# Causal attention layer followed by a group-routed mixture of experts

A Trainium2 kernel in raw Bass, and a series of changes to it. Each change is traced through the code, then its result is given.

The kernel runs each engine as its own instruction stream inside one block, and hand-placed semaphores order every hand-over. The strings START, PAIR, MIDDLE, ROUTE and LAST list work items (norms, projections, scores, transposes, products with V, output projections), and the engines that take part in an item count it through `walk`. Operands are split into a high F32R part and a low remainder, and `three` multiplies them in three passes that accumulate in PSUM. Pool makes the constants and most weight splits, ScalarE copies or exponentiates out of PSUM, VectorE forms the low parts and adds results into `acc`, and the queues move weights and expert rows. Buffers of the routing phase are allocated over the space of the attention buffers, and monotone counts such as `s_pool`, `s_x` and `s_bank_free` tell a waiter which write has landed.

## The inputs

The reference program's inputs, by name, type and shape:

~~~text
L0_attn_x: float32 [2, 1024, 256]
L0_attn_W_K: float32 [16, 128, 256]
L0_attn_W_Q: float32 [16, 128, 256]
L0_attn_W_V: float32 [16, 128, 256]
L0_attn_W_O: float32 [256, 2048]
L0_ffn_router_weight: float32 [32, 256]
L0_ffn_e_score_correction_bias: float32 [32]
L0_ffn_gate_proj: float32 [32, 128, 256]
L0_ffn_up_proj: float32 [32, 128, 256]
L0_ffn_down_proj: float32 [32, 256, 128]
L0_ffn_shared_gate: float32 [256, 256]
L0_ffn_shared_up: float32 [256, 256]
L0_ffn_shared_down: float32 [256, 256]
~~~

## The kernel

This version passes the check below. Parts that the changes do not touch are left out, as marked.

~~~python
import concourse.bass as bass
import numpy as np
from concourse import mybir
from contextlib import ExitStack
F32 = mybir.dt.float32
F32R = mybir.dt.float32r
BF16 = mybir.dt.bfloat16
ALU = mybir.AluOpType
ACT = mybir.ActivationFunctionType
AX = mybir.AxisListType
P = 128
B, S, D = 2, 1024, 256
H, DH = 16, 128
E, I, SI = 32, 128, 256
G, TOPG, TOPK = 8, 4, 8
SCALE = 2.5
EPS = 1e-5
MASKED = -1.0e30
NEVER = -3.0e38
ND = D // P
NT = S // P
NQ = 512
NC = S // NQ
BC = NQ // P
PAIRS = H // 2
EX = E + SI // I
PAIR = """
T0.0 R0.0 R0.1 T0.1 T0.2 X0 R0.2 R0.3 V0.0 T0.3 X1 V0.1 V0.2 T1.0 T1.1 V0.3 X2 R1.0 R1.1 W0.0
W0.1 X3 V1.0 T1.2 T1.3 R1.2 V1.1 V1.2 V1.3 T1.4 T1.5 X4 V1.4 T1.6 T1.7 R1.3 V1.5 X5 V1.6 V1.7 T2.0
T2.1 R2.0 R2.1 W1.0 X6 T2.2 R2.2 R2.3 W1.1 V2.0 T2.3 X7 V2.1 V2.2 T3.0 T3.1 V2.3 X8 T3.2 R3.0 R3.1
W2.0 X9 W2.1 V3.0 T3.3 V3.1 T3.4 V3.2 T3.5 V3.3 V3.4 T3.6 T3.7 R3.2 V3.5 V3.6 V3.7 X10 R3.3 W3.0 W3.1 X11
"""
START = """
N0.0 N0.1 N1.0 N1.1 N0.2 N0.3 Y0.0 Y0.1 N1.2 N1.3 X4 X5 Y1.0 X8 Y1.1 R3.0 X9 R3.1 X6 R3.2 X7
R3.3 X10 X11
"""
MIDDLE = """
T0.0 T0.1 R0.0 R0.1 V0.0 N2.0 N2.1 X0 T0.2 T0.3 R0.2 R0.3 N3.0 V0.1 N2.2 X1 V0.2 N2.3 T1.0 V0.3
T1.1 X2 R1.0 R1.1 W0.0 W0.1 Y2.0 V1.0 T1.2 R1.2 R1.3 V1.1 N3.1 T1.3 X3 T1.4 V1.2 T1.5 V1.3 N3.2
Y2.1 V1.4 T1.6 T1.7 R2.0 V1.5 N3.3 T2.0 Y3.0 V1.6 T2.1 V1.7 T2.2 Y3.1 R2.1 R2.2 W1.0 X4 R2.3 W1.1
# ... lines 41 to 43 left out
ROUTE = """
# ... lines 45 to 50 left out
LAST = """
# ... lines 52 to 56 left out
def items(order):
    return [(w[0], *(int(i) for i in w[1:].split(".")), *([0] * ("." not in w))) for w in order.split()]
PROJ = [(1, "q", 0), (1, "k", 0), (1, "q", 1), (1, "k", 1),
        (0, "q", 0), (0, "k", 0), (0, "q", 1), (0, "k", 1)] + [(None, "v", n) for n in range(NT // 2)]
NX = len(PROJ)
X_OWN = 4
ROWS = 2 * NT
TRS = 2 * (BC + NT)
BANKED = TRS + 2 * 2 * NC
NP = B * PAIRS
STATS, APPLY = 2 * BC + 1, BC + 4
TILES = 96
PT = TILES // 2
WORD = 16
BIG = 16384.0
GU = 2 * ND * I
RING, WC = 8, 2 * GU
PRE, WITH_PRE = 6, 5
PRE_LAST = EX - PRE * WITH_PRE
NEWTON = range(NC, B * NC + 2)
NS = B * NT
NTASK = NS + B * PT
LEAD, DEALT_BEHIND = 4, (26, 34, 42, 50)
NSH = SI // I
TAIL = 36
COMBINE = NT + PT + 6
LAST_ROUTED = NT + B * PT - 1
BY_DVE = 5
BY_PE = NT - BY_DVE
ADDS = NT * TOPK + BY_DVE * TOPK
YQ, XQ, GATHERS = 4, 4, 60
SCATTER_FROM, GATHER_FROM = 15, 15 + NT * TOPK // 2
# ... lines 89 to 97 left out
TASKS = dealt()
def is_rows(g):
    return g < NTASK and TASKS[g][0] == "m"
def routed_at(u):
    return TASKS.index(("m", *divmod(u, PT)))
def step_items(n):
    result = [("A", n + 2, 0)] * (n + 2 < NTASK) + [("E", n + 4, 0)] * is_rows(n + 4)
    return result + [("B", n + 1, 0)] * (n + 1 < NTASK) + [("C", n, 0)]
# ... lines 106 to 131 left out
def woven(order, extra):
    result = list(order)
    for n, item in reversed(list(enumerate(extra))):
        result.insert((n + 1) * len(order) // (len(extra) + 1), item)
    return result
START, PAIR, MIDDLE = items(START), items(PAIR), items(MIDDLE)
ROUTE, LAST = items(ROUTE), items(LAST) + after_attention()
SLOTS = woven(PAIR, [("G", 0, n) for n in range(10)] + [("K", 0, 0), ("Q", 0, 0)])
DISPATCH = woven(PAIR, [("K", 0, n) for n in range(1, 7)] + [("J", 0, 0), ("Z", 0, 0)]
                 + [("K", 0, n) for n in range(7, 19)])
def flat(t):
    return t[:, :, :].rearrange("p a b -> p (a b)")
def walk(order):
    count = {"TW": 0, "V": 0, "XYLMQJZ": 0}
    for kind, k, n in order:
        group = next((g for g in count if kind in g), None)
        yield kind, k, n, count.get(group)
        if group:
            count[group] += 1
def count_of(order, what):
    return next(m for *item, m in walk(order) if tuple(item) == what)
def t_count(k, n):
    return [0, BC, BC + NT, 2 * BC + NT][k] + n
def uses(order):
    return sum(kind in "XYLMQJZ" for kind, _, _ in order)
# ... lines 157 to 165 left out
RUNS = runs()
X_ROUTE, X_SLOTS, X_DISPATCH, X_LAST = RUNS[2][3], RUNS[3][3], RUNS[4][3], RUNS[-1][3]
# ... lines 168 to 178 left out
def pow_count(q):
    return sum(5 if n in NEWTON else 1 for n in range(q))
def apply_count(q):
    return sum(BC if n in NEWTON else APPLY for n in range(q))
def norm_of(order, half):
    return half + B * NC if order in (ROUTE, LAST) else half
def gathered(i):
    return i % NT, i // NT
def scored(k):
    return ((k + 1) // 2) % 2, (k + 1) % 2, k == 3
def width(r):
    return P * (r + 1)
def layer(nc, x, w_a, w_b, w_o, router, bias, experts, out):
    with ExitStack() as ctx:
        build(nc, ctx, x, w_a, w_b, w_o, router, bias, experts, out)
def build(nc, ctx, x, w_a, w_b, w_o, router, bias, experts, out):
    def sb(name, shape, dt=F32, until=ctx):
        return until.enter_context(nc.sbuf_tensor(name, shape, dt))
    def sem(name):
        return ctx.enter_context(nc.semaphore("s_" + name))
    ws = nc.dram_tensor("ws", [EX, P, 2 * GU], F32, kind="Internal").ap()
    xs = [nc.dram_tensor(f"xs_{b}", [TILES * P, D], F32, kind="Internal").ap() for b in range(B)]
# ... lines 201 to 223 left out
    below, thr = sb("below", [P, E, E], BF16), sb("thr", [P, NT])
    tri, ones = sb("tri", [P, P], BF16), sb("ones", [P, P], BF16)
    chosen, seen = sb("chosen", [P, NT, E], BF16), sb("seen", [P, NT + 1, E], BF16)
    slots = [sb(f"slots{b}", [P, NT, TOPK], mybir.dt.int32) for b in range(B)]
    ck = [sb(f"ck{b}", [P, NT, TOPK]) for b in range(B)]
    tiles, base, end = sb("tiles", [P, E]), sb("base", [P, E]), sb("end", [P, E])
    number_int = sb("number_int", [1, TILES], mybir.dt.int32)[:, :]
    number, owner = sb("number", [1, TILES]), sb("owner", [1, TILES])
    need = [sb(f"need{b}", [1, TOPK], mybir.dt.int32) for b in range(B)]
    owners = [sb(f"owners{b}", [1, TILES // WORD], mybir.dt.int32) for b in range(B)]
    bit, gain = sb("bit", [1, TILES]), sb("gain", [1, TILES])
    bits = sb("bits", [1, TILES // WORD])
    ends = [sb(f"ends{b}", [1, E], mybir.dt.int32) for b in range(B)]
    expT_b1, counts_b1 = raw_a[0:E, :], raw_b[:, 0:(NT + 1) * E]
    with ExitStack() as attention:
        prob = [sb(f"prob{c}", [P, BC, NQ * (c + 1)], F32, attention) for c in range(NC)]
        pT_hi = [sb(f"pT_hi{n}", [P, NQ], F32R, attention) for n in range(3)]
        pT_lo = [sb(f"pT_lo{n}", [P, NQ], F32R, attention) for n in range(3)]
        split_to = [sb(f"split_to{n}", [P, 2 * GU + 2 * D], F32R, attention) for n in range(2)]
        raw = [sb(f"raw{n}", [P, GU + D], F32, attention) for n in range(2)]
        v_hi = [sb(f"v_hi{a}", [P, NT, DH], F32R, attention) for a in range(2)]
        v_lo = [sb(f"v_lo{a}", [P, NT, DH], F32R, attention) for a in range(2)]
        v_raw = sb("v_raw", [P, NT, DH], F32, attention)
        q_hi = [sb(f"q_hi{a}", [P, S], F32R, attention) for a in range(2)]
        q_lo = [sb(f"q_lo{a}", [P, S], F32R, attention) for a in range(2)]
        k_hi = [sb(f"k_hi{a}", [P, S], F32R, attention) for a in range(2)]
        k_lo = [sb(f"k_lo{a}", [P, S], F32R, attention) for a in range(2)]
        b_hi, b_lo = [sb(w, [P, 512], F32R, attention) for w in ("b_hi", "b_lo")]
        raw_o = sb("raw_o", [P, 2, D], F32, attention)
        o_hi = [sb(f"o_hi{a}", [P, D], F32R, attention) for a in range(2)]
        o_lo = [sb(f"o_lo{a}", [P, D], F32R, attention) for a in range(2)]
        pL_hi, pL_lo = [sb(w, [P, 2 * P], F32R, attention) for w in ("pL_hi", "pL_lo")]
        z_hi, z_lo = [sb(w, [P, NQ], F32R, attention) for w in ("z_hi", "z_lo")]
    with ExitStack() as routing:
        sb("below_split", [P, 6 * S + 6 * NQ], F32, routing)
        room_b0 = [sb(f"room{n}", [P, S], F32, routing) for n in range(3)]
        counts_b0 = sb("counts", [P, (NT + 1) * E], F32, routing)
        expT_b0 = sb("expT", [E, S], F32, routing)
# ... lines 262 to 290 left out
    ps_s = [ctx.enter_context(nc.psum_tensor(f"ps_s{n}", [P, S], F32)) for n in range(2)]
    ps_t = [ctx.enter_context(nc.psum_tensor(f"ps_t{n}", [P, NQ], F32)) for n in range(2)]
    ps_z = ctx.enter_context(nc.psum_tensor("ps_z", [P, NQ], F32))
    ps_x = ctx.enter_context(nc.psum_tensor("ps_x", [P, NQ], F32))
# ... lines 295 to 301 left out
    s_raw_a, s_raw_b = sem("raw_a"), sem("raw_b")
    s_raw_o = [sem(f"raw_o{a}") for a in range(2)]
    s_stats, s_pow, s_apply = sem("stats"), sem("pow"), sem("apply")
    s_a, s_b, s_v1 = sem("split_a"), sem("split_b"), sem("split_v1")
    s_o = [sem(f"split_o{a}") for a in range(2)]
    s_pool = sem("pool_hi")
    s_scores, s_max, s_exp = sem("scores"), sem("max"), sem("exp")
    s_bank, s_hi, s_bank_free = sem("bank"), sem("pT_hi"), sem("bank_free")
    s_pv = sem("pv")
    s_x, s_x_hi, s_x_free = sem("x"), sem("x_hi"), sem("x_free")
    s_z_hi, s_z_lo = sem("z_hi"), sem("z_lo")
    s_inv = sem("inv_sum")
    s_route, s_seen, s_slots, s_tables = sem("route"), sem("seen"), sem("slots"), sem("tables")
# ... lines 315 to 324 left out
    s_yg, s_acc = [sem(f"yg{n}") for n in range(GATHERS)], sem("acc")
    s_diagonal, s_sum = sem("diagonal"), sem("sum")
    s_need = sem("need")
    s_out = [sem(f"out{b}") for b in range(B)]
    EXP0, BANK0, PV0, X0, O0 = 2, 2, 3, 1, 1
    WS0, YS0 = 16, 16
    CONSTS = 25 + WORD
    X_SCORES = [X0 + x_before + count_of(order, ("M", b, 0)) + 1
                for b, (order, x_before) in enumerate([(ROUTE, X_ROUTE), (LAST, X_LAST)])]
    X_RANKS = [X0 + x_before + count_of(order, ("Q", b, 0)) + 1
               for b, (order, x_before) in enumerate([(SLOTS, X_SLOTS), (LAST, X_LAST)])]
    X_NEED = [X0 + x_before + count_of(order, ("Z", b, 0)) + 1
              for b, (order, x_before) in enumerate([(DISPATCH, X_DISPATCH), (LAST, X_LAST)])]
    X_TOKENS = X0 + X_LAST + count_of(LAST, ("Y", 2 * NC - 1, ND - 1)) + 1
    def done(g):
        what, b, i = TASKS[g]
        return (s_y, 2 * (b * PT + i) + 2) if what == "m" else (s_y_shared, b * NT + i + 1)
    def y_done(b, t):
        return b * TILES + t
    block = ctx.enter_context(nc.Block())
    @block.sync
    def _(sp):
        for n in range(B * NT // 2):
            b, t = divmod(2 * n, NT)
            sp.dma_start(acc[:, 2 * n:2 * n + 2, :],
                         x[b, t * P:(t + 2) * P, :].rearrange("(t p) d -> p t d", p=P))\
                .then_inc(s_load[n], 16)
        sp.dma_start(rw[:, :, :], router).then_inc(s_in, 16)
        sp.dma_start(bias_bc[:, :], bias.partition_broadcast(P)).then_inc(s_in, 16)
        for n in range(2):
            sp.dma_start(raw[n][:, 0:GU], experts[n][:, 0:GU]).then_inc(s_raw[n], 16)
            sp.sem_inc(s_ws[n], WS0)
        sp.wait_ge(s_const, CONSTS)
        def store_split(e, p, k, last):
            sp.wait_ge(s_pre, p * PRE + k + 1)
            sp.dma_start(ws[e], split_to[k % 2][:, 0:2 * GU].bitcast(F32)).then_inc(s_ws[k % 2], 16)
            if not last:
                sp.dma_start(raw[k % 2][:, 0:GU], experts[e + 2][:, 0:GU]).then_inc(s_raw[k % 2], 16)
        def pair(p, now, then, count, fill):
            sp.wait_ge(s_a, 2 * (p + 1))
            if then is not None:
                sp.dma_start(raw_a[:, :], w_a[then]).then_inc(s_raw_a, 16)
            if count:
                store_split(p * PRE, p, 0, False)
# ... lines 369 to 392 left out
        def relay(b, place):
            sp.wait_ge(s_ring[place % RING if b == 0 else (-1 - place) % RING],
                       32 * (place // RING + (1 if b == 0 else E // RING)))
            sp.sem_inc(s_w, 1)
        def load(slot, which):
            sp.dma_start(ring[slot].bitcast(F32), ws[which]).then_inc(s_ring[slot], 16)
            sp.dma_start(ring_down[slot], experts[which][:, GU:]).then_inc(s_ring[slot], 16)
        def until_done(b, e):
            until = sp.value_load(ends[b][0:1, e:e + 1], min_val=0, max_val=TILES)
            sp.wait_ge(s_y, until + y_done(b, 0))
# ... lines 403 to 433 left out
    def _(pool):
# ... lines 435 to 448 left out
        def split(hi, lo, src, count, done):
            pool.tensor_tensor(hi, src, zero[:, 0:1].to_broadcast([P, src.shape[-1]]),
                               ALU.add).then_inc(s_pool, 1)
            pool.wait_ge(s_pool, count + 1)
            pool.tensor_tensor(lo, src, hi.bitcast(F32), ALU.subtract).then_inc(done, 1)
        def power(q):
            pool.wait_ge(s_stats, (q + 1) * STATS)
            k, own = q % 2, pow_count(q)
            pool.tensor_tensor(inv[:, k, :], var[:, k, :],
                               neg_half[:, 0:1].to_broadcast([P, BC]), ALU.pow).then_inc(s_pow, 1)
            if q not in NEWTON:
                return
            pool.wait_ge(s_apply, apply_count(q - 1))
            pool.wait_ge(s_pow, own + 1)
            pool.tensor_tensor(tmp[:, k, :], inv[:, k, :], inv[:, k, :], ALU.mult).then_inc(s_pow, 1)
            pool.wait_ge(s_pow, own + 2)
            pool.tensor_tensor(tmp2[:, k, :], tmp[:, k, :], var[:, k, :], ALU.mult).then_inc(s_pow, 1)
            pool.wait_ge(s_pow, own + 3)
            pool.tensor_scalar(tmp[:, k, :], tmp2[:, k, :], -0.5, 1.5, ALU.mult, ALU.add).then_inc(s_pow, 1)
            pool.wait_ge(s_pow, own + 4)
            pool.tensor_tensor(scale[:, k, :], inv[:, k, :], tmp[:, k, :], ALU.mult).then_inc(s_pow, 1)
        def split_a(count):
            for part in range(2):
                at = slice(part * 512, (part + 1) * 512)
                split(a_hi[:, at], a_lo[:, at], raw_a[:, at], count + part, s_a)
        power(0)
        power(1)
        pool.wait_ge(s_apply, APPLY - BC)
        pool.wait_ge(s_raw_a, 16)
        split_a(0)
        pool.wait_ge(s_raw_b, 16)
        split(b_hi[:, :], b_lo[:, :], raw_b[:, :], 2, s_b)
        pool.wait_ge(s_raw_o[0], 16)
        split(o_hi[0][:, :], o_lo[0][:, :], raw_o[:, 0, :], 3, s_o[0])
        pool.wait_ge(s_in, 32)
        split(flat(rw_hi), flat(rw_lo), flat(rw), 4, s_router)
        pool.memset(pL_hi[:, 0:P].bitcast(F32), 0.0).then_inc(s_const, 1)
        pool.memset(pL_lo[:, 0:P].bitcast(F32), 0.0).then_inc(s_const, 1)
        pool.memset(flat(taken), 0.0).then_inc(s_const, 1)
        pool.memset(ones[:, :], 1.0).then_inc(s_const, 1)
        pool.memset(seen[:, 0, :], 0.0).then_inc(s_const, 1)
        pool.memset(tri[:, :], 1.0).then_inc(s_const, 1)
        pool.memset(below[:, :, :], 1.0).then_inc(s_const, 1)
        pool.memset(earlier[:, :, :], 1.0).then_inc(s_const, 1)
        pool.memset(gain[:, :], 0.0).then_inc(s_const, 1)
        for i in range(WORD):
            pool.memset(bit[:, :].rearrange("p (w i) -> p w i", i=WORD)[:, :, i],
                        float(2 ** (4 + i)) if i else 0.0).then_inc(s_const, 1)
        pool.iota(number_int, pattern=[[1, TILES]], base=0, channel_multiplier=0).then_inc(s_const, 1)
        pool.iota(thr_int, pattern=[[P, NT]], base=0, channel_multiplier=0).then_inc(s_const, 1)
        pool.wait_ge(s_const, 18 + 1 + WORD)
        pool.tensor_copy(number[:, :], number_int).then_inc(s_const, 1)
        pool.tensor_copy(thr[:, 1:], thr_int[:, 1:]).then_inc(s_const, 1)
        pool.memset(thr[:, 0:1], -1.0).then_inc(s_const, 1)
        pool.affine_select(out=tri[:, :], in_=tri[:, :], compare_op=ALU.is_gt, fill=0.0,
                           base=0, pattern=[[1, P]], channel_multiplier=-1).then_inc(s_const, 1)
        pool.affine_select(out=below[:, :, :], in_=below[:, :, :], compare_op=ALU.is_gt, fill=0.0,
                           base=0, pattern=[[1, E], [-1, E]], channel_multiplier=0).then_inc(s_const, 1)
        pool.affine_select(out=earlier[:, :, :], in_=earlier[:, :, :], compare_op=ALU.is_gt, fill=0.0,
                           base=0, pattern=[[1, G], [-1, G]], channel_multiplier=0).then_inc(s_const, 1)
        def split_v1(p, count, x_before):
            pool.wait_ge(s_x_free, x_before + X0)
            pool.wait_ge(s_pv, PV0 + p * TRS)
            split(flat(v_hi[1]), flat(v_lo[1]), flat(v_raw), count, s_v1)
        def split_o1(p, count):
            pool.wait_ge(s_raw_o[1], 16 * p + 16)
            pool.wait_ge(s_bank, p * BANKED + 1)
            split(o_hi[1][:, :], o_lo[1][:, :], raw_o[:, 1, :], count, s_o[1])
        def pre_split(p, k, count):
            pool.wait_ge(s_raw[k % 2], 16 * (PRE // 2 * p + k // 2) + 16)
            pool.wait_ge(s_ws[k % 2], 16 * (PRE // 2 * p + k // 2) + WS0)
            split(split_to[k % 2][:, 0:GU], split_to[k % 2][:, GU:2 * GU], raw[k % 2][:, 0:GU], count, s_pre)
        def scatter(b, i):
            t, k = divmod(i, TOPK)
            pool.indirect_dma_start(
                xs[b], bass.IndirectOffsetOnAxis(ap=slots[b][:, t, k:k + 1], axis=0),
                xn[:, t, :], None).then_inc(s_xs[b], 16)
        def paced_scatters(p, values, done):
            for n, v in enumerate(values):
                pool.wait_ge(s_pv, PV0 + p * TRS + v)
                scatter(0, (p - PAIRS - 3) * 16 + done + n)
        def pair(b, p, order, x_before):
            early = b == 0
            looped = not isinstance(p, int)
            own = PRE if looped and early else PRE_LAST * (not looped and p == WITH_PRE)
            n = (6 + PRE) * p + 5 if own else 6 * p + 5 + EX
            if order is not LAST:
                pool.wait_ge(s_raw_a, 16 * p + 32)
                pool.wait_ge(s_x, x_before)
                split_a(n)
                n += 2
                if order is MIDDLE:
# ... lines 541 to 543 left out
                    power(4)
                    power(5)
                if own:
                    pre_split(p, 0, n)
                    n += 1
            split_v1(p, n, x_before)
            split_o1(p, n + 1)
            n += 2
            for k in range(1, min(own, 3)):
                pre_split(p, k, n)
                n += 1
            if order is LAST:
                return
            dispatching = not early and p >= PAIRS + 3
# ... lines 558 to 567 left out
            pool.wait_ge(s_raw_o[0], 16 * p + 32)
            pool.wait_ge(s_pv, PV0 + p * TRS + t_count(2, 0) + 1)
            split(o_hi[0][:, :], o_lo[0][:, :], raw_o[:, 0, :], n + 1, s_o[0])
            n += 2
# ... lines 572 to 579 left out
        def behind_task(g):
            pool.wait_ge(*done(g))
        def gather(b, i):
            t, k = gathered(i)
            n = (b * NT * TOPK + i) % GATHERS
            pool.indirect_dma_start(
                yg[n], None, xs[b],
                bass.IndirectOffsetOnAxis(ap=slots[b][:, t, k:k + 1], axis=0)).then_inc(s_yg[n], 16)
# ... lines 588 to 605 left out
                        behind_task(GATHER_FROM + i // 2)
                    gather(b, k * NT + t)
    @block.tensor
    def _(pe):
        pe.sem_inc(s_pv, PV0)
        pe.wait_ge(s_const, 8)
        def three(to, w_hi, w_lo, m_hi, m_lo, start, stop, joins=False):
            pe.matmul(to, w_hi, m_hi, start=start, stop=False, skip_group_check=joins)
            pe.matmul(to, w_hi, m_lo, start=False, stop=False, skip_group_check=joins)
            return pe.matmul(to, w_lo, m_hi, start=False, stop=stop, skip_group_check=joins)
        def transpose_xn(q, d, bank):
            for t in range(BC):
                pe.wait_ge(s_apply, apply_count(q + 1) - BC + t + 1)
                last = pe.transpose(bank[:, t * P:(t + 1) * P],
                                    xn[:, q % NC * BC + t, d * P:(d + 1) * P], ident[:, :])
            last.then_inc(s_x, 1)
        def project(b, n, bank, weights):
# ... lines 623 to 626 left out
            else:
                pe.wait_ge(s_a, weights)
                w_hi, w_lo = a_hi, a_lo
            if what == "v":
# ... lines 631 to 644 left out
            last.then_inc(s_x, 1)
        def scores(a, r, row, x_need):
            pe.wait_ge(s_exp, row + EXP0 - 1)
            pe.wait_ge(s_x_free, x_need + X0)
            q = slice(r * P, (r + 1) * P)
# ... lines 650 to 652 left out
            for k0 in range(0, width(r), NQ):
                k1 = max(min(width(r), k0 + NQ), k0 + 2 * P)
                diagonal = k0 <= r * P < k1
                last = three(to[:, k0:k1], q_hi[a][:, q], q_lo[a][:, q], k_hi[a][:, k0:k1],
                             k_lo[a][:, k0:k1], not diagonal, True, diagonal)
            last.then_inc(s_scores, 1)
        def transpose(c, n, bank, use, rows):
            pe.wait_ge(s_bank_free, use + BANK0 - 1)
            pe.wait_ge(s_exp, rows + EXP0)
            for j in range(max(n - c * BC, 0), BC):
                last = pe.transpose(bank[:, j * P:(j + 1) * P], prob[c][:, j, n * P:(n + 1) * P],
                                    ident[:, :])
            last.then_inc(s_bank, 1)
        def times_v(a, c, n, t, t_use):
            pe.wait_ge(s_bank_free, t_use + BANK0 + 1)
            diag = max(n - c * BC, 0)
            if diag == BC - 1:
                m_hi, m_lo, q0 = pL_hi[:, :], pL_lo[:, :], (BC - 2) * P
            else:
                q0 = diag * P
                m_hi, m_lo = pT_hi[t % 3][:, q0:], pT_lo[t % 3][:, q0:]
            three(ps_z[:, q0:], v_hi[a][:, n, :], v_lo[a][:, n, :], m_hi, m_lo, n == 0,
                  n == (c + 1) * BC - 1).then_inc(s_pv, 1)
        def project_out(a, n, bank, use, chunk, weights):
            pe.wait_ge(s_bank_free, use + BANK0 - 1)
            pe.wait_ge(s_z_lo, chunk)
            pe.wait_ge(s_o[a], weights)
            for j in range(2):
                q = slice((2 * n + j) * P, (2 * n + j + 1) * P)
                last = three(bank[:, j * D:(j + 1) * D], z_hi[:, q], z_lo[:, q],
                             o_hi[a][:, :], o_lo[a][:, :], True, True)
            last.then_inc(s_bank, 1)
        def attend(kind, k, n, m, p, order, x_before):
# ... lines 686 to 694 left out
            elif kind == "V":
                if a == 1 and n == 0:
                    pe.wait_ge(s_v1, p + 1)
                times_v(a, c, n, m, p * BANKED + count_of(order, ("T", k, n)))
            elif kind == "W":
                project_out(a, n, ps_t[m % 2], p * BANKED + m, p * 4 + k + 1,
                            p + 1 if a == 0 else p + 1 + O0)
        def logits(b, c, to):
            at = slice(b * S + c * NQ, b * S + (c + 1) * NQ)
            for d in range(ND):
                last = three(to[0:E, :], rw_hi[:, d, :], rw_lo[:, d, :], xT_hi[:, d, at],
                             xT_lo[:, d, at], d == 0, d == ND - 1)
            last.then_inc(s_x, 1)
        def transpose_scores(to, b):
            for t in range(NT):
                last = pe.transpose(to[:, t * E:(t + 1) * E], expT[b][:, t * P:(t + 1) * P],
                                    ident[0:E, 0:E])
            last.then_inc(s_x, 1)
# ... lines 713 to 719 left out
        def turn(to, t, rows):
            pe.transpose(to, t, ident[0:rows, 0:rows]).then_inc(s_x, 1)
# ... lines 722 to 804 left out
        def moe(kind, g):
            if kind == "A":
                gate_up(g)
            elif kind == "B":
                transpose_h(g)
            elif kind == "C":
                down(g)
            elif kind == "E":
                transpose_rows(g)
# ... lines 814 to 863 left out
            if kind == "D":
                add_gathered(g, k)
            else:
                moe(kind, g)
    @block.scalar
    def _(act):
        act.dma_start(raw_a[:, :], w_a[0]).then_inc(s_raw_a, 16)
        act.dma_start(raw_b[:, :], w_b[0]).then_inc(s_raw_b, 16)
        act.dma_start(raw_o[:, 0, :], w_o[0]).then_inc(s_raw_o[0], 16)
        act.sem_inc(s_exp, EXP0)
        def xn_high(half, d, bank, use):
            act.wait_ge(s_x, use + 1)
            act.activation(xT_hi[:, d, half * NQ:(half + 1) * NQ], bank[:, :],
                           ACT.Copy).then_inc(s_x_hi, 1)
        def project(n, bank, use):
            a, what, part = PROJ[n]
            act.wait_ge(s_x, use + 1)
            if what == "v":
                src = bank[:, :].rearrange("p (t a h) -> p a t h", t=2, a=2)
                t = slice(2 * part, 2 * part + 2)
                act.activation(v_raw[:, t, :], src[:, 1], ACT.Copy)
                act.activation(v_hi[0][:, t, :], src[:, 0], ACT.Copy).then_inc(s_x_hi, 1)
            elif what == "q":
                act.activation(q_hi[a][:, part * NQ:(part + 1) * NQ], bank[:, :], ACT.Copy,
                               scale=DH ** -0.5).then_inc(s_x_hi, 1)
            else:
                act.activation(k_hi[a][:, part * NQ:(part + 1) * NQ], bank[:, :],
                               ACT.Copy).then_inc(s_x_hi, 1)
        def exponentials(r, row):
            act.wait_ge(s_max, row + 1)
            c, j = r // BC, r % BC
            act.activation(prob[c][:, j, 0:width(r)], ps_s[r % 2][:, 0:width(r)], ACT.Exp,
                           bias=neg_max[:, r:r + 1],
                           accum_out=row_sum[:, c, j:j + 1]).then_inc(s_exp, 1)
        def attend(kind, k, n, m, p):
            c = k % 2
# ... lines 900 to 902 left out
                exponentials(r, (p + 1) * ROWS + r if is_next else p * ROWS + na * NT + r)
            elif kind == "T":
                t = t_count(k, n)
                act.wait_ge(s_bank, p * BANKED + m + 1)
                act.wait_ge(s_pv, p * TRS + t + PV0 - 2)
                j = max(n - c * BC, 0)
                to = pL_hi[:, P:] if j == BC - 1 else pT_hi[t % 3][:, j * P:]
                act.activation(to, ps_t[m % 2][:, j * P:], ACT.Copy).then_inc(s_hi, 1)
            elif kind == "V" and n == (c + 1) * BC - 1:
                act.wait_ge(s_pv, p * TRS + m + PV0 + 1)
                act.activation(z_hi[:, :], ps_z[:, :], ACT.Copy).then_inc(s_z_hi, 1)
        def load_rows(q):
            b, i = divmod(q, PT // 2)
            if i == 0:
                act.wait_ge(s_xs[b], 16 * NT * TOPK)
            act.dma_start(xq[q % XQ], xs[b][i * NQ:(i + 1) * NQ, :].rearrange("(t p) d -> p t d", p=P))\
                .then_inc(s_xq[q % XQ], 16)
        def rows_due(u):
            q = u // 2 + XQ
            if u % 2 == 0 or q >= B * PT // 2 or PT // 2 <= q < PT // 2 + XQ - 2:
                return []
            return range(PT // 2, q + 1) if q == PT // 2 + XQ - 2 else [q]
        def store_rows(q):
            b, i = divmod(q, PT // 2)
            act.wait_ge(s_y_out, 2 * q + 2)
            act.dma_start(xs[b][i * NQ:(i + 1) * NQ, :].rearrange("(t p) d -> p t d", p=P),
                          yq[q % YQ].rearrange("p (t d) -> p t d", d=D)).then_inc(s_ys[q % YQ], 16)
        def moe(kind, g):
            what, b, i = TASKS[g]
            u = b * PT + i
            if kind == "A":
                act.wait_ge(s_gu, g + 1)
                act.activation(sg[g % 2].rearrange("p (j i) -> p j i", j=2),
                               ps_gu[g % 2].rearrange("p (j m i) -> p j m i", j=2, m=2)[:, :, 0],
                               ACT.Silu).then_inc(s_silu, 1)
                if g == 0:
                    for q in range(XQ):
                        load_rows(q)
            elif kind == "B":
                act.wait_ge(s_hT, g + 1)
                if g >= 2:
                    act.wait_ge(*done(g - 2))
                act.activation(hT[g % 2], ps_hT, ACT.Copy).then_inc(s_hT_out, 1)
                if g >= 2 and g - 2 != LAST_ROUTED and is_rows(g - 2) and TASKS[g - 2][2] % 2:
                    store_rows((TASKS[g - 2][1] * PT + TASKS[g - 2][2]) // 2)
            elif kind == "C" and what == "m":
                act.wait_ge(*done(g))
                q = u // 2
                if q >= YQ and u % 2 == 0:
                    act.wait_ge(s_ys[q % YQ], YS0 + 16 * (q // YQ))
                act.activation(yq[q % YQ][:, u % 2 * NQ:(u % 2 + 1) * NQ], ps_y[g % 2],
                               ACT.Copy).then_inc(s_y_out, 1)
                if g == LAST_ROUTED:
                    store_rows(u // 2)
            elif kind == "E":
                act.wait_ge(s_xT, u + 1)
                act.wait_ge(s_gu, 1 if u < 2 else routed_at(u - 2) + 1)
                act.activation(xs_hi[u % 2], ps_xT[u % 2], ACT.Copy).then_inc(s_xs_hi, 1)
                for q in rows_due(u):
                    load_rows(q)
        for kind, k, n, m in walk(START):
            bank = [ps_x, ps_z][(m or 0) % 2]
            if kind == "Y":
                xn_high(k, n, bank, m)
            elif kind == "X":
                project(k, bank, m)
            elif kind == "R":
                exponentials(n, n)
        def pair(_, p, order, x_before):
            for kind, k, n, m in walk(order):
# ... lines 973 to 980 left out
                elif kind == "M":
                    act.wait_ge(s_x, x_before + m + 1)
                    act.activation(flat(score), ps_x[:, 0:NT * E], ACT.Copy).then_inc(s_x_hi, 1)
                elif kind == "Q":
                    act.wait_ge(s_x, x_before + m + 1)
                    act.activation(counts[k], ps_x[:, 0:(NT + 1) * E], ACT.Copy).then_inc(s_x_hi, 1)
                elif kind == "J":
                    act.wait_ge(s_x, x_before + m + 1)
# ... lines 989 to 1007 left out
    def _(dve):
        dve.sem_inc(s_bank_free, BANK0)
        dve.sem_inc(s_x_free, X0)
        def norm(q, stage):
            k, tile = q % 2, q % (B * NC) * BC
            if stage < 2 and q < B * NC:
                dve.wait_ge(s_load[2 * q + stage], 16)
            if stage < 2:
                own = q * STATS
                for t in range(2 * stage, 2 * stage + 2):
                    dve.bn_stats(stats[:, k, t, :], acc[:, tile + t, :]).then_inc(s_stats, 1)
                if stage == 1:
                    dve.wait_ge(s_stats, own + BC)
                    for t in range(BC):
                        dve.bn_aggr(mv[:, k, t, :], stats[:, k, t, :]).then_inc(s_stats, 1)
                    dve.wait_ge(s_stats, own + 2 * BC)
                    dve.tensor_scalar(var[:, k, :], mv[:, k, :, 1], EPS, None,
                                      ALU.add).then_inc(s_stats, 1)
                return
            if stage == 2:
                own = apply_count(q)
                dve.wait_ge(s_pow, pow_count(q + 1))
                if q not in NEWTON:
                    dve.tensor_tensor(tmp[:, k, :], inv[:, k, :], inv[:, k, :],
                                      ALU.mult).then_inc(s_apply, 1)
                    dve.wait_ge(s_apply, own + 1)
                    dve.tensor_tensor(tmp2[:, k, :], tmp[:, k, :], var[:, k, :],
                                      ALU.mult).then_inc(s_apply, 1)
                    dve.wait_ge(s_apply, own + 2)
                    dve.tensor_scalar(tmp[:, k, :], tmp2[:, k, :], -0.5, 1.5, ALU.mult, ALU.add)\
                        .then_inc(s_apply, 1)
                    dve.wait_ge(s_apply, own + 3)
                    dve.tensor_tensor(scale[:, k, :], inv[:, k, :], tmp[:, k, :],
                                      ALU.mult).then_inc(s_apply, 1)
                    dve.wait_ge(s_apply, own + 4)
            for t in range(2 * stage - 4, 2 * stage - 2):
                dve.tensor_scalar(xn[:, q % NC * BC + t, :], acc[:, tile + t, :], mv[:, k, t, 0:1],
                                  scale[:, k, t:t + 1], ALU.subtract, ALU.mult).then_inc(s_apply, 1)
        def xn_low(half, d, bank, use):
            at = slice(half * NQ, (half + 1) * NQ)
            dve.wait_ge(s_x_hi, use + 1)
            dve.tensor_tensor(xT_lo[:, d, at], bank[:, :], xT_hi[:, d, at].bitcast(F32),
                              ALU.subtract).then_inc(s_x_free, 1)
        def project(n, bank, use):
            a, what, part = PROJ[n]
            dve.wait_ge(s_x_hi, use + 1)
            if what == "v":
                src = bank[:, :].rearrange("p (t a h) -> p a t h", t=2, a=2)
                t = slice(2 * part, 2 * part + 2)
                dve.tensor_tensor(v_lo[0][:, t, :], src[:, 0], v_hi[0][:, t, :].bitcast(F32),
                                  ALU.subtract).then_inc(s_x_free, 1)
            elif what == "q":
                at = slice(part * NQ, (part + 1) * NQ)
                dve.scalar_tensor_tensor(q_lo[a][:, at], bank[:, :], DH ** -0.5,
                                         q_hi[a][:, at].bitcast(F32), ALU.mult,
                                         ALU.subtract).then_inc(s_x_free, 1)
            else:
                at = slice(part * NQ, (part + 1) * NQ)
                dve.tensor_tensor(k_lo[a][:, at], bank[:, :], k_hi[a][:, at].bitcast(F32),
                                  ALU.subtract).then_inc(s_x_free, 1)
        def maximum(r, row):
            dve.wait_ge(s_scores, row + 1)
            dve.tensor_reduce(neg_max[:, r:r + 1], ps_s[r % 2][:, 0:width(r)], AX.X, ALU.max,
                              negate=True).then_inc(s_max, 1)
        def attend(kind, k, n, m, b, p):
            a, c = k // 2, k % 2
            if kind == "R":
                na, c_, is_next = scored(k)
                r = c_ * BC + n
                maximum(r, (p + 1) * ROWS + r if is_next else p * ROWS + na * NT + r)
            elif kind == "T":
                t = t_count(k, n)
                j = max(n - c * BC, 0)
                hi = pL_hi[:, P:] if j == BC - 1 else pT_hi[t % 3][:, j * P:]
                lo = pL_lo[:, P:] if j == BC - 1 else pT_lo[t % 3][:, j * P:]
                dve.wait_ge(s_hi, p * TRS + t + 1)
                dve.tensor_tensor(lo, ps_t[m % 2][:, j * P:], hi.bitcast(F32),
                                  ALU.subtract).then_inc(s_bank_free, 1)
                if n == 0:
                    dve.reciprocal(inv_sum[:, c, :], row_sum[:, c, :]).then_inc(s_inv, 1)
            elif kind == "V" and n == (c + 1) * BC - 1:
                dve.wait_ge(s_z_hi, p * 4 + k + 1)
                dve.tensor_tensor(z_lo[:, :], ps_z[:, :], z_hi[:, :].bitcast(F32),
                                  ALU.subtract).then_inc(s_z_lo, 1)
            elif kind == "W":
                dve.wait_ge(s_bank, p * BANKED + m + 1)
                dve.wait_ge(s_inv, p * 4 + k + 1)
                for j in range(2):
                    q = 2 * n + j
                    to = acc[:, b * NT + c * BC + q, :]
                    last = dve.scalar_tensor_tensor(
                        to, ps_t[m % 2][:, j * D:(j + 1) * D], inv_sum[:, c, q:q + 1],
                        to, ALU.mult, ALU.add)
                last.then_inc(s_bank_free, 1)
        routed = 0
        def step(*instructions):
            nonlocal routed
            for instruction in instructions:
                instruction.then_inc(s_route, 1)
            routed += len(instructions)
        def ready():
            dve.wait_ge(s_route, routed)
# ... lines 1110 to 1248 left out
        def last_write(b, t, signal, count):
            if (b, t) in written:
                dve.wait_ge(*written[b, t])
            written[b, t] = signal, count
        def moe(kind, g):
            what, b, i = TASKS[g]
            u = b * PT + i
            if kind == "A":
                dve.wait_ge(s_silu, g + 1)
                if g >= 2:
                    dve.wait_ge(s_hT, g - 1)
                by = [t.rearrange("p (j i) -> p j i", j=2) for t in (h[g % 2], sg[g % 2])]
                dve.tensor_tensor(by[0], by[1],
                                  ps_gu[g % 2].rearrange("p (j m i) -> p j m i", j=2, m=2)[:, :, 1],
                                  ALU.mult).then_inc(s_h, 1)
            elif kind == "C" and what == "s":
                if g == 0:
                    dve.wait_ge(s_bank_free, BANK0 + NP * BANKED)
                dve.wait_ge(*done(g))
                last_write(b, i, s_y_add, b * NT + i + 1)
                to = acc[:, b * NT + i, :]
                dve.tensor_tensor(to, ps_y[g % 2][:, 0:D], to, ALU.add).then_inc(s_y_add, 1)
            elif kind == "E":
                dve.wait_ge(s_xs_hi, u + 1)
                dve.tensor_tensor(xs_lo[u % 2], ps_xT[u % 2], xs_hi[u % 2].bitcast(F32),
                                  ALU.subtract).then_inc(s_xs_lo, 1)
        def combine(b, i):
            t, k = gathered(i)
# ... lines 1277 to 1280 left out
            dve.scalar_tensor_tensor(to, yg[at % GATHERS], ck[b][:, t, k:k + 1], to,
                                     ALU.mult, ALU.add).then_inc(s_acc, 1)
        for kind, k, n, m in walk(START):
            bank = [ps_x, ps_z][(m or 0) % 2]
            if kind == "N":
                norm(k, n)
            elif kind == "Y":
                xn_low(k, n, bank, m)
            elif kind == "X":
                project(k, bank, m)
            elif kind == "R":
                maximum(n, n)
        dve.wait_ge(s_in, 32)
        dve.wait_ge(s_const, CONSTS)
        def pair(b, p, order, x_before):
            for kind, k, n, m in walk(order):
                if kind == "N":
                    if n == 0 and order is LAST and k >= NC:
                        use = count_of(order, ("W", k, 1)) + 1
                        dve.wait_ge(s_bank_free, BANK0 + p * BANKED + use)
                    if n == 2 and order is LAST and k == NC:
                        dve.wait_ge(s_xs[0], 16 * NT * TOPK)
# ... lines 1303 to 1307 left out
                elif kind == "L":
                    dve.wait_ge(s_x_hi, x_before + m + 1)
                    part = expT[k][:, n * NQ:(n + 1) * NQ]
                    dve.tensor_scalar(part, part, 1.0, None, ALU.add).then_inc(s_x_free, 1)
                elif kind == "M":
                    dve.wait_ge(s_x_hi, x_before + m + 1)
# ... lines 1314 to 1349 left out
def kernel(**inputs):
    import concourse.bacc as bacc
    from concourse.bass_utils import run_bass_kernel_spmd
    def by_chunk(w):
        w = np.swapaxes(w, -1, -2)
        w = w.reshape(*w.shape[:-2], ND, P, w.shape[-1])
        return np.swapaxes(w, -3, -2)
# ... lines 1357 to 1362 left out
    def shared(w):
        return w.reshape(SI // I, I, D)
# ... lines 1365 to 1380 left out
    args = [nc.dram_tensor(k, v.shape, mybir.dt.from_np(v.dtype), kind="ExternalInput").ap()
            for k, v in arrays.items()]
    out = nc.dram_tensor("out_dram", (B, S, D), F32, kind="ExternalOutput").ap()
# ... lines 1384 to 1387 left out
~~~

## The check

Each version is built for the chip and then run in the instruction-level simulator with its race detector on. The run must end, and the outputs must be finite and agree with the reference within bounds. A version can fail by a data race (a PSUM bank conflict among them), a semaphore race, a deadlock, NaN or inf, wrong values, a read of memory that it has not written, or a refusal by the build. The simulator fills memory that was never written with NaN and refuses most reads of bytes that still belong to an earlier tile.

## Change 1, to the kernel above

~~~diff
--- before.py
+++ after.py
@@ -227,7 +227,7 @@
     slots = [sb(f"slots{b}", [P, NT, TOPK], mybir.dt.int32) for b in range(B)]
     ck = [sb(f"ck{b}", [P, NT, TOPK]) for b in range(B)]
     tiles, base, end = sb("tiles", [P, E]), sb("base", [P, E]), sb("end", [P, E])
-    number_int = sb("number_int", [1, TILES], mybir.dt.int32)[:, :]
+    number_int = flat(score)[0:1, 0:TILES].bitcast(mybir.dt.int32)
     number, owner = sb("number", [1, TILES]), sb("owner", [1, TILES])
     need = [sb(f"need{b}", [1, TOPK], mybir.dt.int32) for b in range(B)]
     owners = [sb(f"owners{b}", [1, TILES // WORD], mybir.dt.int32) for b in range(B)]
@@ -240,7 +240,7 @@
         pT_hi = [sb(f"pT_hi{n}", [P, NQ], F32R, attention) for n in range(3)]
         pT_lo = [sb(f"pT_lo{n}", [P, NQ], F32R, attention) for n in range(3)]
         split_to = [sb(f"split_to{n}", [P, 2 * GU + 2 * D], F32R, attention) for n in range(2)]
-        raw = [sb(f"raw{n}", [P, GU + D], F32, attention) for n in range(2)]
+        raw = [sb(f"raw{n}", [P, GU + (D, 32)[n]], F32, attention) for n in range(2)]
         v_hi = [sb(f"v_hi{a}", [P, NT, DH], F32R, attention) for a in range(2)]
         v_lo = [sb(f"v_lo{a}", [P, NT, DH], F32R, attention) for a in range(2)]
         v_raw = sb("v_raw", [P, NT, DH], F32, attention)
~~~

The change replaces the separate tile `number_int` with an int32 view of the first `TILES` columns of `score` on partition 0, and narrows `raw[1]` from `GU + D` to `GU + 32` columns. Two things are to be checked: whether every other write to those bytes of `score` is ordered after Pool's `tensor_copy` into `number`, and whether `counts_b0` and `expT_b0` still end within the space of `raw`.

Pool fills the view with `pool.iota(number_int`, passes `pool.wait_ge(s_const, 18 + 1 + WORD)` at 35, and reads it in `pool.tensor_copy(number[:, :], number_int)`, increment 36. VectorE enters its first pair only behind `dve.wait_ge(s_const, CONSTS)`, which is 41. ScalarE's `act.activation(flat(score), ps_x[:, 0:NT * E], ACT.Copy)` serves `"M"` items, which belong to ROUTE and LAST, and it waits for PE's `s_x`. PE gets there past `pe.wait_ge(s_bank_free, use + BANK0 - 1)`; from use 2 on this needs 3, one more than the initial `BANK0`, and VectorE adds that one inside a pair. The order is Pool's copy, VectorE, PE, ScalarE, so the write to `score` comes last.

`below_split` takes 6 * 1024 + 6 * 512 = 9216 columns, exactly `prob` (2048 + 4096) and the six `pT` tiles. `room_b0` takes 3072, exactly the two `split_to` tiles. `counts_b0` (9 * 32 = 288) and `expT_b0` (1024) then need 1312. `raw` now offers 768 + 544 = 1312, so they end at its last column. The weight loads use `0:GU`, 512 of the 544 columns.

Verdict: it passes the check.

Result: the version passed the check.

## Change 2, to the kernel above

~~~diff
--- before.py
+++ after.py
@@ -328,7 +328,7 @@
     s_out = [sem(f"out{b}") for b in range(B)]
     EXP0, BANK0, PV0, X0, O0 = 2, 2, 3, 1, 1
     WS0, YS0 = 16, 16
-    CONSTS = 25 + WORD
+    CONSTS = 23 + WORD
     X_SCORES = [X0 + x_before + count_of(order, ("M", b, 0)) + 1
                 for b, (order, x_before) in enumerate([(ROUTE, X_ROUTE), (LAST, X_LAST)])]
     X_RANKS = [X0 + x_before + count_of(order, ("Q", b, 0)) + 1
~~~

The change lowers `CONSTS`, the value of `s_const` for which the sync and vector engines wait, from `25 + WORD` to `23 + WORD`. Two things are to be checked: whether every reader of `below` and `earlier` is ordered after Pool's last two `affine_select` instructions, and whether everything that the sync engine does after its wait on `s_const` needs only the constants which the lower count covers.

Pool's last six increments of `s_const` are 36 to 41; `tri` is 39, `below` 40 and `earlier` 41. At 39 VectorE may therefore start its pairs while the last two are still being written. PAIR holds only T, R, X, V and W items, for which VectorE reads neither table, and ROUTE comes as `RUNS[2]`. In pair 0, `split_v1` stands behind both `affine_select` instructions on Pool. The Trainium skill, GPSIMD Engine Reference, says that each core takes its instructions in turn and that one completes when all eight cores are done, so `s_v1` at 1 means that both tables are written. PE waits `pe.wait_ge(s_v1, p + 1)` at V2.0, ScalarE follows through `s_pv` at V2.3, and VectorE through `dve.wait_ge(s_z_hi, p * 4 + k + 1)`. Routing starts after that chain.

Behind its own wait, the sync engine's `pair` first takes `sp.wait_ge(s_a, 2 * (p + 1))` and reloads `raw_a`; `store_split` waits for `s_pre`, `relay` for `s_ring`, and `until_done` for `s_y`. These move weights, pass on a count or read `ends`, and none of them names `below` or `earlier`, so neither late table is needed there.

Verdict: it passes the check.

Result: the version passed the check.

## Change 3, to the kernel above

~~~diff
--- before.py
+++ after.py
@@ -31,7 +31,7 @@
 W2.0 X9 W2.1 V3.0 T3.3 V3.1 T3.4 V3.2 T3.5 V3.3 V3.4 T3.6 T3.7 R3.2 V3.5 V3.6 V3.7 X10 R3.3 W3.0 W3.1 X11
 """
 START = """
-N0.0 N0.1 N1.0 N1.1 N0.2 N0.3 Y0.0 Y0.1 N1.2 N1.3 X4 X5 Y1.0 X8 Y1.1 R3.0 X9 R3.1 X6 R3.2 X7
+N0.0 N0.1 P0 P1 N0.2 N0.3 N1.0 Y0.0 Y0.1 N1.1 X4 N1.2 N1.3 X5 X8 Y1.0 X9 Y1.1 R3.0 R3.1 X6 R3.2 X7
 R3.3 X10 X11
 """
 MIDDLE = """
@@ -66,6 +66,7 @@
 NP = B * PAIRS
 STATS, APPLY = 2 * BC + 1, BC + 4
 TILES = 96
+WARM = 100
 PT = TILES // 2
 WORD = 16
 BIG = 16384.0
@@ -341,19 +342,23 @@
         return (s_y, 2 * (b * PT + i) + 2) if what == "m" else (s_y_shared, b * NT + i + 1)
     def y_done(b, t):
         return b * TILES + t
+    def load_x(queue, n):
+        b, t = divmod(2 * n, NT)
+        queue.dma_start(acc[:, 2 * n:2 * n + 2, :],
+                        x[b, t * P:(t + 2) * P, :].rearrange("(t p) d -> p t d", p=P))\
+            .then_inc(s_load[n], 16)
     block = ctx.enter_context(nc.Block())
     @block.sync
     def _(sp):
-        for n in range(B * NT // 2):
-            b, t = divmod(2 * n, NT)
-            sp.dma_start(acc[:, 2 * n:2 * n + 2, :],
-                         x[b, t * P:(t + 2) * P, :].rearrange("(t p) d -> p t d", p=P))\
-                .then_inc(s_load[n], 16)
+        for n in (0, 2, 3):
+            load_x(sp, n)
         sp.dma_start(rw[:, :, :], router).then_inc(s_in, 16)
         sp.dma_start(bias_bc[:, :], bias.partition_broadcast(P)).then_inc(s_in, 16)
         for n in range(2):
             sp.dma_start(raw[n][:, 0:GU], experts[n][:, 0:GU]).then_inc(s_raw[n], 16)
             sp.sem_inc(s_ws[n], WS0)
+        for n in range(NT // 2, B * NT // 2):
+            load_x(sp, n)
         sp.wait_ge(s_const, CONSTS)
         def store_split(e, p, k, last):
             sp.wait_ge(s_pre, p * PRE + k + 1)
@@ -473,9 +478,7 @@
                 split(a_hi[:, at], a_lo[:, at], raw_a[:, at], count + part, s_a)
         power(0)
         power(1)
-        pool.wait_ge(s_apply, APPLY - BC)
-        pool.wait_ge(s_raw_a, 16)
-        split_a(0)
+        pool.wait_ge(s_apply, 2 * APPLY)
         pool.wait_ge(s_raw_b, 16)
         split(b_hi[:, :], b_lo[:, :], raw_b[:, :], 2, s_b)
         pool.wait_ge(s_raw_o[0], 16)
@@ -609,6 +612,8 @@
     def _(pe):
         pe.sem_inc(s_pv, PV0)
         pe.wait_ge(s_const, 8)
+        for _ in range(WARM):
+            pe.matmul(ps_s[0][:, 0:P], ident_bf[:, :], causal[:, :], start=True, stop=True)
         def three(to, w_hi, w_lo, m_hi, m_lo, start, stop, joins=False):
             pe.matmul(to, w_hi, m_hi, start=start, stop=False, skip_group_check=joins)
             pe.matmul(to, w_hi, m_lo, start=False, stop=False, skip_group_check=joins)
@@ -867,6 +872,7 @@
                 moe(kind, g)
     @block.scalar
     def _(act):
+        load_x(act, 1)
         act.dma_start(raw_a[:, :], w_a[0]).then_inc(s_raw_a, 16)
         act.dma_start(raw_b[:, :], w_b[0]).then_inc(s_raw_b, 16)
         act.dma_start(raw_o[:, 0, :], w_o[0]).then_inc(s_raw_o[0], 16)
@@ -960,6 +966,10 @@
                 act.activation(xs_hi[u % 2], ps_xT[u % 2], ACT.Copy).then_inc(s_xs_hi, 1)
                 for q in rows_due(u):
                     load_rows(q)
+        act.wait_ge(s_raw_a, 16)
+        for part in range(2):
+            at = slice(part * 512, (part + 1) * 512)
+            act.activation(a_hi[:, at], raw_a[:, at], ACT.Copy).then_inc(s_pool, 1)
         for kind, k, n, m in walk(START):
             bank = [ps_x, ps_z][(m or 0) % 2]
             if kind == "Y":
@@ -1284,6 +1294,11 @@
             bank = [ps_x, ps_z][(m or 0) % 2]
             if kind == "N":
                 norm(k, n)
+            elif kind == "P":
+                dve.wait_ge(s_pool, k + 1)
+                at = slice(k * 512, (k + 1) * 512)
+                dve.tensor_tensor(a_lo[:, at], raw_a[:, at], a_hi[:, at].bitcast(F32),
+                                  ALU.subtract).then_inc(s_a, 1)
             elif kind == "Y":
                 xn_low(k, n, bank, m)
             elif kind == "X":
~~~

The change moves the first split of `raw_a` from Pool to ScalarE and VectorE, reorders `START` and the loads of `x`, and adds `WARM` matmuls into `ps_s[0]`. Two things are to be checked: whether both ScalarE increments of `s_pool` land before Pool's first `split` counts from 2, and whether `ident_bf` and `causal` are written once `s_const` reaches 8.

ScalarE raises `s_pool` to 1 and 2 as the halves of `a_hi` land. VectorE's P0 and P1 wait for 1 and 2, write `a_lo` and raise `s_a` to 2. In START both precede N0.2, the first item that raises `s_apply`. Each of the first two norms adds `APPLY` = 8, so 16 needs N1.3. Pool's `pool.wait_ge(s_apply, 2 * APPLY)` stands before its first split; hence `b_hi` is increment 3, as `count` 2 expects, and `b`, `o` and the router reach the 5 from which `pair` counts. Reaching N1.3 takes from Pool `power(0)`, `power(1)` and the first eight increments of `s_const`, which all precede that wait, and for X4 `s_a` at 1, which VectorE itself supplies.

Pool's wait for 35 follows 27 printed increments, which leaves 8 ahead of them, and 6 more give `CONSTS` = 41. Everything from the ninth on is printed and fills `pL_hi` through `earlier`; `ident_bf` and `causal` belong to the first eight, which `pe.wait_ge(s_const, 8)` covers. The `WARM` products and later scores into `ps_s[0]` are both PE writes in program order, and the x loads keep one `s_load[n]` each.

Verdict: it passes the check.

Result: the version passed the check.

## Change 4, on top of change 2

~~~diff
--- before.py
+++ after.py
@@ -227,7 +227,7 @@
     slots = [sb(f"slots{b}", [P, NT, TOPK], mybir.dt.int32) for b in range(B)]
     ck = [sb(f"ck{b}", [P, NT, TOPK]) for b in range(B)]
     tiles, base, end = sb("tiles", [P, E]), sb("base", [P, E]), sb("end", [P, E])
-    number_int = sb("number_int", [1, TILES], mybir.dt.int32)[:, :]
+    number_int = flat(score)[0:1, 0:TILES].bitcast(mybir.dt.int32)
     number, owner = sb("number", [1, TILES]), sb("owner", [1, TILES])
     need = [sb(f"need{b}", [1, TOPK], mybir.dt.int32) for b in range(B)]
     owners = [sb(f"owners{b}", [1, TILES // WORD], mybir.dt.int32) for b in range(B)]
@@ -252,7 +252,8 @@
         raw_o = sb("raw_o", [P, 2, D], F32, attention)
         o_hi = [sb(f"o_hi{a}", [P, D], F32R, attention) for a in range(2)]
         o_lo = [sb(f"o_lo{a}", [P, D], F32R, attention) for a in range(2)]
-        pL_hi, pL_lo = [sb(w, [P, 2 * P], F32R, attention) for w in ("pL_hi", "pL_lo")]
+        pL = sb("pL", [P, P], F32, attention)
+        v_last = [sb(f"v_last{a}", [P, NC, DH], F32, attention) for a in range(2)]
         z_hi, z_lo = [sb(w, [P, NQ], F32R, attention) for w in ("z_hi", "z_lo")]
     with ExitStack() as routing:
         sb("below_split", [P, 6 * S + 6 * NQ], F32, routing)
@@ -482,8 +483,6 @@
         split(o_hi[0][:, :], o_lo[0][:, :], raw_o[:, 0, :], 3, s_o[0])
         pool.wait_ge(s_in, 32)
         split(flat(rw_hi), flat(rw_lo), flat(rw), 4, s_router)
-        pool.memset(pL_hi[:, 0:P].bitcast(F32), 0.0).then_inc(s_const, 1)
-        pool.memset(pL_lo[:, 0:P].bitcast(F32), 0.0).then_inc(s_const, 1)
         pool.memset(flat(taken), 0.0).then_inc(s_const, 1)
         pool.memset(ones[:, :], 1.0).then_inc(s_const, 1)
         pool.memset(seen[:, 0, :], 0.0).then_inc(s_const, 1)
@@ -496,7 +495,7 @@
                         float(2 ** (4 + i)) if i else 0.0).then_inc(s_const, 1)
         pool.iota(number_int, pattern=[[1, TILES]], base=0, channel_multiplier=0).then_inc(s_const, 1)
         pool.iota(thr_int, pattern=[[P, NT]], base=0, channel_multiplier=0).then_inc(s_const, 1)
-        pool.wait_ge(s_const, 18 + 1 + WORD)
+        pool.wait_ge(s_const, 16 + 1 + WORD)
         pool.tensor_copy(number[:, :], number_int).then_inc(s_const, 1)
         pool.tensor_copy(thr[:, 1:], thr_int[:, 1:]).then_inc(s_const, 1)
         pool.memset(thr[:, 0:1], -1.0).then_inc(s_const, 1)
@@ -509,7 +508,8 @@
         def split_v1(p, count, x_before):
             pool.wait_ge(s_x_free, x_before + X0)
             pool.wait_ge(s_pv, PV0 + p * TRS)
-            split(flat(v_hi[1]), flat(v_lo[1]), flat(v_raw), count, s_v1)
+            pool.tensor_copy(v_last[1][:, :, :], v_raw[:, BC - 1::BC, :]).then_inc(s_pool, 1)
+            split(flat(v_hi[1]), flat(v_lo[1]), flat(v_raw), count + 1, s_v1)
         def split_o1(p, count):
             pool.wait_ge(s_raw_o[1], 16 * p + 16)
             pool.wait_ge(s_bank, p * BANKED + 1)
@@ -531,7 +531,7 @@
             early = b == 0
             looped = not isinstance(p, int)
             own = PRE if looped and early else PRE_LAST * (not looped and p == WITH_PRE)
-            n = (6 + PRE) * p + 5 if own else 6 * p + 5 + EX
+            n = (7 + PRE) * p + 5 if own else 7 * p + 5 + EX
             if order is not LAST:
                 pool.wait_ge(s_raw_a, 16 * p + 32)
                 pool.wait_ge(s_x, x_before)
@@ -547,8 +547,8 @@
                     pre_split(p, 0, n)
                     n += 1
             split_v1(p, n, x_before)
-            split_o1(p, n + 1)
-            n += 2
+            split_o1(p, n + 2)
+            n += 3
             for k in range(1, min(own, 3)):
                 pre_split(p, k, n)
                 n += 1
@@ -665,14 +665,13 @@
             last.then_inc(s_bank, 1)
         def times_v(a, c, n, t, t_use):
             pe.wait_ge(s_bank_free, t_use + BANK0 + 1)
-            diag = max(n - c * BC, 0)
-            if diag == BC - 1:
-                m_hi, m_lo, q0 = pL_hi[:, :], pL_lo[:, :], (BC - 2) * P
-            else:
-                q0 = diag * P
-                m_hi, m_lo = pT_hi[t % 3][:, q0:], pT_lo[t % 3][:, q0:]
+            q0 = max(n - c * BC, 0) * P
+            if n == (c + 1) * BC - 1:
+                pe.matmul(ps_z[:, q0:], v_last[a][:, c, :], pL[:, :], start=False, stop=True).then_inc(s_pv, 1)
+                return
+            m_hi, m_lo = pT_hi[t % 3][:, q0:], pT_lo[t % 3][:, q0:]
             three(ps_z[:, q0:], v_hi[a][:, n, :], v_lo[a][:, n, :], m_hi, m_lo, n == 0,
-                  n == (c + 1) * BC - 1).then_inc(s_pv, 1)
+                  False).then_inc(s_pv, 1)
         def project_out(a, n, bank, use, chunk, weights):
             pe.wait_ge(s_bank_free, use + BANK0 - 1)
             pe.wait_ge(s_z_lo, chunk)
@@ -882,6 +881,8 @@
                 src = bank[:, :].rearrange("p (t a h) -> p a t h", t=2, a=2)
                 t = slice(2 * part, 2 * part + 2)
                 act.activation(v_raw[:, t, :], src[:, 1], ACT.Copy)
+                if part % 2:
+                    act.activation(v_last[0][:, part // 2, :], src[:, 0, 1], ACT.Copy)
                 act.activation(v_hi[0][:, t, :], src[:, 0], ACT.Copy).then_inc(s_x_hi, 1)
             elif what == "q":
                 act.activation(q_hi[a][:, part * NQ:(part + 1) * NQ], bank[:, :], ACT.Copy,
@@ -906,7 +907,7 @@
                 act.wait_ge(s_bank, p * BANKED + m + 1)
                 act.wait_ge(s_pv, p * TRS + t + PV0 - 2)
                 j = max(n - c * BC, 0)
-                to = pL_hi[:, P:] if j == BC - 1 else pT_hi[t % 3][:, j * P:]
+                to = pL[:, :] if j == BC - 1 else pT_hi[t % 3][:, j * P:]
                 act.activation(to, ps_t[m % 2][:, j * P:], ACT.Copy).then_inc(s_hi, 1)
             elif kind == "V" and n == (c + 1) * BC - 1:
                 act.wait_ge(s_pv, p * TRS + m + PV0 + 1)
@@ -1078,11 +1079,13 @@
             elif kind == "T":
                 t = t_count(k, n)
                 j = max(n - c * BC, 0)
-                hi = pL_hi[:, P:] if j == BC - 1 else pT_hi[t % 3][:, j * P:]
-                lo = pL_lo[:, P:] if j == BC - 1 else pT_lo[t % 3][:, j * P:]
                 dve.wait_ge(s_hi, p * TRS + t + 1)
-                dve.tensor_tensor(lo, ps_t[m % 2][:, j * P:], hi.bitcast(F32),
-                                  ALU.subtract).then_inc(s_bank_free, 1)
+                if j == BC - 1:
+                    dve.sem_inc(s_bank_free, 1)
+                else:
+                    dve.tensor_tensor(pT_lo[t % 3][:, j * P:], ps_t[m % 2][:, j * P:],
+                                      pT_hi[t % 3][:, j * P:].bitcast(F32),
+                                      ALU.subtract).then_inc(s_bank_free, 1)
                 if n == 0:
                     dve.reciprocal(inv_sum[:, c, :], row_sum[:, c, :]).then_inc(s_inv, 1)
             elif kind == "V" and n == (c + 1) * BC - 1:
~~~

The change replaces `pL_hi` and `pL_lo` with one fp32 `pL` multiplied by `v_last`, frees that turn's bank with a bare `dve.sem_inc`, and places `number_int` in `score`. Two things are to be checked: whether each `s_bank_free` count that `times_v` awaits implies that its `pT_lo` is written, and whether the `s_pool` counts match the extra `tensor_copy` in `split_v1`.

`s_bank_free` starts at 2 and gains one for each T or W item. In PAIR, T1.6 is item 12 and brings it to 15; T1.7 is item 13 and brings it to 16. V1.6 waits in `times_v` for 12 + `BANK0` + 1 = 15, meaning that T1.6's subtraction into `pT_lo[1]` has landed. T1.7 has j = 3, so its increment is now `dve.sem_inc(s_bank_free, 1)`. The Trainium skill, PSUM — Partial Sum Buffer, states that such a sequencer instruction waits only for dispatch of earlier engine instructions.

The items are adjacent in PAIR. Before the bare increment VectorE waits only for `s_hi` at 12. Behind that stand ScalarE's copy, PE's T1.7 (which needs `s_bank_free` at 14, T1.5) and `s_pv` at 12 (V1.4); none needs T1.6's subtraction. The increment may thus make the 15 while that subtraction still runs, and V1.6 multiplies by unwritten `pT_lo`. The count no longer names one write.

In `split_v1` the copy takes one `s_pool` count and the split uses `count + 1`; `n + 2`, `n += 3` and `(7 + PRE) * p + 5` agree, so that place holds.

Verdict: it fails with a semaphore race.

Result: the version failed with a semaphore race.

~~~text
SemaphoreRace: PE (I-3925) waits for semaphore $129 s_bank_free >= 15, which can be met by DVE (I-21209) (incremented it to 15) and also by DVE (I-21213) (incremented it to 16): on hardware the wait may pass after either.
~~~

## Change 5, on top of change 3

~~~diff
--- before.py
+++ after.py
@@ -228,7 +228,7 @@
     slots = [sb(f"slots{b}", [P, NT, TOPK], mybir.dt.int32) for b in range(B)]
     ck = [sb(f"ck{b}", [P, NT, TOPK]) for b in range(B)]
     tiles, base, end = sb("tiles", [P, E]), sb("base", [P, E]), sb("end", [P, E])
-    number_int = sb("number_int", [1, TILES], mybir.dt.int32)[:, :]
+    number_int = flat(score)[0:1, 0:TILES].bitcast(mybir.dt.int32)
     number, owner = sb("number", [1, TILES]), sb("owner", [1, TILES])
     need = [sb(f"need{b}", [1, TOPK], mybir.dt.int32) for b in range(B)]
     owners = [sb(f"owners{b}", [1, TILES // WORD], mybir.dt.int32) for b in range(B)]
@@ -241,7 +241,7 @@
         pT_hi = [sb(f"pT_hi{n}", [P, NQ], F32R, attention) for n in range(3)]
         pT_lo = [sb(f"pT_lo{n}", [P, NQ], F32R, attention) for n in range(3)]
         split_to = [sb(f"split_to{n}", [P, 2 * GU + 2 * D], F32R, attention) for n in range(2)]
-        raw = [sb(f"raw{n}", [P, GU + D], F32, attention) for n in range(2)]
+        raw = [sb(f"raw{n}", [P, GU + (D, 32)[n]], F32, attention) for n in range(2)]
         v_hi = [sb(f"v_hi{a}", [P, NT, DH], F32R, attention) for a in range(2)]
         v_lo = [sb(f"v_lo{a}", [P, NT, DH], F32R, attention) for a in range(2)]
         v_raw = sb("v_raw", [P, NT, DH], F32, attention)
@@ -306,7 +306,7 @@
     s_a, s_b, s_v1 = sem("split_a"), sem("split_b"), sem("split_v1")
     s_o = [sem(f"split_o{a}") for a in range(2)]
     s_pool = sem("pool_hi")
-    s_scores, s_max, s_exp = sem("scores"), sem("max"), sem("exp")
+    s_scores, s_row, s_max, s_exp = sem("scores"), sem("row"), sem("max"), sem("exp")
     s_bank, s_hi, s_bank_free = sem("bank"), sem("pT_hi"), sem("bank_free")
     s_pv = sem("pv")
     s_x, s_x_hi, s_x_free = sem("x"), sem("x_hi"), sem("x_free")
~~~

The change makes `number_int` a view of `score`, narrows `raw[1]` to `GU + 32` columns, and declares a semaphore `s_row` which no shown line uses. Two things are to be checked: whether `counts_b0` and `expT_b0` still end within the space of `raw`, and whether every other write to the shared bytes of `score` is ordered after Pool's `tensor_copy` into `number`.

`below_split` covers 9216 columns, the sum of `prob` (6144) and six `pT` tiles of 512. The three `room_b0` tiles of 1024 cover the two `split_to` tiles of 1536. So `counts_b0` starts at column 0 of `raw[0]`, takes (8 + 1) * 32 = 288, and `expT_b0` takes the next 1024, ending at 1312. `raw[0]` has 768 columns and `raw[1]` now 544, together 1312. `v_hi` begins just behind, and the loads into `raw` fill 512 columns of each, so nothing is cut.

Pool's iota into the view is awaited at `s_const` 35, and the copy into `number` is increment 36. VectorE's wait for `CONSTS` = 41 stands between START and its first pair. ScalarE copies into `flat(score)` for `"M"`, in ROUTE and LAST, once PE has raised `s_x`; PE's transposes from use 2 of pair 0 onwards needed `s_bank_free` above its initial 2, which VectorE raises inside a pair. The copy into `number` thus precedes that write.

`s_row` was undefined in the version it starts from, so no line taken over from there waits on it or raises it.

Verdict: it passes the check.

Result: the version passed the check.

## Change 6, on top of change 3

~~~diff
--- before.py
+++ after.py
@@ -478,7 +478,9 @@
                 split(a_hi[:, at], a_lo[:, at], raw_a[:, at], count + part, s_a)
         power(0)
         power(1)
-        pool.wait_ge(s_apply, 2 * APPLY)
+        pool.wait_ge(s_apply, APPLY - BC)
+        pool.wait_ge(s_raw_a, 16)
+        split_a(0)
         pool.wait_ge(s_raw_b, 16)
         split(b_hi[:, :], b_lo[:, :], raw_b[:, :], 2, s_b)
         pool.wait_ge(s_raw_o[0], 16)
~~~

The change makes Pool wait for `APPLY - BC` on `s_apply` and for `s_raw_a`, then run `split_a(0)`, while the ScalarE and VectorE split of `raw_a` stays. Two things are to be checked: whether each awaited `s_pool` count still identifies the one write that its waiter needs, and whether all writes to `a_hi` and `a_lo` are ordered with each other and before the readers that `s_a` releases.

ScalarE has raised `s_pool` to 2 for the halves of `a_hi`. `split_a(0)` then raises it to 3 and 4 while waiting for 1 and 2, and the split of `b` raises it to 5 while waiting for 3. Each wait is already met before the write it stands for, so these counts identify nothing: a fault, but one that lies behind Pool's first write to `a_hi`, which is issued ahead of all those waits.

That write follows `power(1)`, which needs `s_stats` at 18, the end of N1.1. In START N1.1 comes after Y0.1 and before X4, so Pool knows that PE's transposes for Y0.1 are done, and nothing later. `s_apply` at 4 came with N0.2, and `s_raw_a` at 16 preceded P0. PE meanwhile goes on to X4: P1 has brought `s_a` to 2, `project` takes `w_hi, w_lo = a_hi, a_lo`, and `three` reads `a_hi` against the high and the low part of xT. No semaphore from these products reaches Pool before it writes. Pool overwrites `a_hi` while PE may be reading it, which is a data race.

Verdict: it fails with a data race.

Result: the version failed with a data race.

~~~text
RaceCondition: Single-core race (core 0)
WRITE(a_hi) without proper synchronization with prior op READ(a_hi) which is PE instruction #110, but this WRITE is only synchronized with PE instructions through #108.
Prior Instruction I-3564 :  PE Matmult out=[dt.float32@ps_x_set:[[512, 128], [1, 512]]] in=[dt.float32r@xT_lo_set:[[4096, 128], [1, 512]], dt.float32r@a_hi_set:[[1024, 128], [1, 128]]] start_tensor_calc=False stop_tensor_calc=False tile_size=(128, 128) tile_position=(0, 0) 
Current Instruction I-1090 :  PL TensorTensor wait:S[s_raw_a]>=16 out=[dt.float32r@a_hi_set:[[1024, 128], [1, 512]]] in=[dt.float32@raw_a_set:[[1024, 128], [1, 512]], dt.float32@zero_set:[[1, 128], [0, 512]]] op=AluOpType.add  update:S[s_pool_hi]++1
~~~
